# A change to a kernel

A Trainium2 kernel in raw Bass. Each change is traced through the code before it is run; then its result is given, and at the end why.

## The inputs

The reference program's inputs, by name, type and shape:

~~~text
x: float32 [4, 512, 512]
fside_BxS2xS2_0: float32 [4, 512, 512]
ctx_1024: float32 [4, 512, 256]
L0_attn_w_qa: float32 [512, 384]
L0_attn_q_norm_w: float32 [384]
L0_attn_w_qb: float32 [384, 3072]
L0_attn_w_kva: float32 [512, 192]
L0_attn_kv_norm_w: float32 [128]
L0_attn_w_kvb: float32 [128, 4096]
L0_attn_w_o: float32 [2048, 512]
L0_ffn_router_w: float32 [8, 512]
L0_ffn_w1: float32 [8, 512, 128]
L0_ffn_w2: float32 [8, 128, 512]
L0_ffn_w3: float32 [8, 512, 128]
~~~

## The kernel

This version passes the check below. Parts that the changes do not touch are left out, as marked.

~~~python
import concourse.bass as bass
from concourse import mybir
from contextlib import ExitStack
import math
B, L, D = 4, 512, 512
P = 128
TB = L // P
NT = B * TB
DC = D // P
H, DN, DR, DV = 16, 128, 64, 128
QL, KVL = 384, 128
QC = QL // P
AW = QL + KVL + DR
NPAIR = B * H // 2
# ... lines 15 to 20 left out
def decoder_layer(nc, x, fside, ctxw, w_qa, q_norm_w, w_qb, w_kva, kv_norm_w, w_kvb, w_o,
# ... lines 22 to 24 left out
    RMAX = bass.bass_isa.ReduceOp.max
    es = ExitStack()
    def sem(name):
        return es.enter_context(nc.semaphore(name))
    def at(t, off, n):
        return t[:, off:off + n] if isinstance(off, int) else t[:, bass.ds(off, n)]
    x1_dram = nc.dram_tensor("x_after_attention", (B, L, D), fp32, kind="Internal").ap()
    with es:
        ident16 = es.enter_context(nc.sbuf_tensor("ident16", [P, P], fp16))
# ... lines 34 to 40 stand in the diff
        amax = scal[:, 8:13]
        amx = scal[:, 13:18]
        ainv = scal[:, 18:23]
        uk = scal[:, 23:24]
        sc_exp = scal[:, 24:25]
        sc_y = scal[:, 25:26]
        sc_kr = scal[:, 26:27]
        ua2 = scal[:, 27:29]
# ... lines 49 to 54 stand in the diff
        place = [0]
        def take(cols, dt=fp32):
            words = cols if dt in (fp32, u32) else (cols + 1) // 2
            a = arena[:, place[0]:place[0] + words]
            place[0] += words
# ... lines 60 to 62 left out
        WQ = take(2 * QC * H * DN, fp16)
        WR = take(2 * QC * H * DR, fp16)
        early_free = place[0]
        WO = take(2 * H * D, fp16)
# ... lines 67 to 69 left out
        CT_N, CN_N, KR_N = 2 * (QC + 1) * L, 2 * TB * KVL, 3 * L
# ... lines 71 to 76 left out
        XA = take(TB * D)
# ... lines 78 to 83 left out
        XT = take(D)
# ... lines 85 to 104 left out
        SO = arena[:, early_free:early_free + H * D]
        place[0] = fixed
        SB = take(QC * H * (DN + DR))
        SK = take(H * (DN + DV))
        HB = take(2 * 2 * QC * DN, fp16)
# ... lines 110 to 113 left out
        HO = take(2 * 2 * D, fp16)
        HBT = take(2 * 2 * QC * P, fp16)
        HKT = take(2 * 2 * 2 * P, fp16)
        assert place[0] <= prepared
        const_made = sem("const_made")
        tab_in = sem("tab_in")
        wa_in, wb_in, wk_in, wo_in, nw_in = (sem(n) for n in ("wa_in", "wb_in", "wk_in", "wo_in", "nw_in"))
        normed = sem("normed")
# ... lines 122 to 127 stand in the diff
        hw_qh, hw_ql, hw_oh, hw_ol = sem("hw_qh"), sem("hw_ql"), sem("hw_oh"), sem("hw_ol")
        dve_set = sem("dve_set")
        xt_in, ln_stat, ln_agg, ln_var, ln_rstd, xn_made, xn_hi, xn_lo = (
            sem(n) for n in ("xt_in", "ln_stat", "ln_agg", "ln_var", "ln_rstd", "xn_made", "xn_hi", "xn_lo"))
        xn_t, xn_te, qa_mm, kv_mm, sq_done, sv_made, srq_made = (
            sem(n) for n in ("xn_t", "xn_te", "qa_mm", "kv_mm", "sq_done", "sv_made", "srq_made"))
        cf_made, ch_hi, ch_lo, kr_own, kr_made, cn_made, ct_t, kr_t, ct_te, kr_te = (
            sem(n) for n in ("cf_made", "ch_hi", "ch_lo", "kr_own", "kr_made", "cn_made", "ct_t", "kr_t", "ct_te", "kr_te"))
        srq_pow = sem("srq_pow")
        s_mm, s_max, s_bias, s_exp, s_rc, s_hi, s_lo, pt_t, pt_te = (
            sem(n) for n in ("s_mm", "s_max", "s_bias", "s_exp", "s_rc", "s_hi", "s_lo", "pt_t", "pt_te"))
        s_r4 = sem("s_r4")
        pv_mm, o_hi, o_lo, qn_mm, qn_hi, qn_lo = (sem(n) for n in ("pv_mm", "o_hi", "o_lo", "qn_mm", "qn_hi", "qn_lo"))
        r_mm, r_rot, r_sum, r_hi, r_split, r_th, r_tl, r_teh, r_tel = (
            sem(n) for n in ("r_mm", "r_rot", "r_sum", "r_hi", "r_split", "r_th", "r_tl", "r_teh", "r_tel"))
        y_mm, y_added, xa_in, xa_out = sem("y_mm"), sem("y_added"), sem("xa_in"), sem("xa_out")
        TRI = ((0, 0), (0, 1), (1, 0))
        S_BANKS, T_BANK, O_BANK, Y_BANK, Q_BANK, R_BANK, P_BANK = (0, 1), 2, 3, 4, 5, 6, 7
# ... lines 146 to 151 left out
        def rows_of(par, first, n, rows, tile):
            v = at(arena16, place_of(par) + first, n).rearrange("p (a q) -> p a q", a=rows)
            return v[:, :, tile * P:(tile + 1) * P] if isinstance(tile, int) else v[:, :, bass.ds(tile * P, P)]
        def part_ct(par, tile):
            return rows_of(par, 0, CT_N, 2 * (QC + 1), tile)
# ... lines 157 to 160 left out
        def ct(par, hl, chunk, tok, n):
            return at(arena16, place_of(par) + ((hl * 4 + chunk) * L + tok), n)
        def cn(par, hl, tile):
            return at(arena16, place_of(par) + (CT_N + (hl * TB + tile) * P), P)
        def kr(par, kind, tok, n):
            return at(arena16, place_of(par) + (CT_N + CN_N + kind * L + tok), n)
        def wq(hl, chunk, head):
            return at(WQ, (hl * QC + chunk) * H * DN + head * DN, DN)
        def wr(hl, chunk, pair):
            return at(WR, (hl * QC + chunk) * H * DR + pair * 2 * DR, 2 * DR)
        def wo(hl, head):
            return at(WO, head * (2 * D) + hl * D, D)
        def ot(gpar, hl, head, tok, n):
            return at(OT, gpar * (2 * GH * L) + head * L + (hl * GH) * L + tok, n)
        def qn(h, hl, tok, n):
            return QN[:, (h * 2 + hl) * L + tok:(h * 2 + hl) * L + tok + n]
        def qr(par, kind, tok, n):
            return QR[:, (par * 3 + kind) * L + tok:(par * 3 + kind) * L + tok + n]
        def pt(hp, hl, kt, q, n):
            o = ((hp * 2 + hl) * TB + kt) * L + q
            return PT[:, o:o + n]
        def walk(eng, pair):
# ... lines 183 to 188 left out
            with eng.Fori(3, 12) as d:
# ... lines 190 to 192 left out
            with eng.Fori(12, 15) as d:
# ... lines 194 to 202 left out
        XALL_AT = XA_AT - (B - 1) * TB * D
        XALL = arena[:, XALL_AT:XALL_AT + NT * D]
        place[0] = 0
        WF = [take(TB * D) for _ in range(2)]
        WC = [take(TB * INNER) for _ in range(2)]
# ... lines 208 to 212 left out
        NX = [take(TB * D) for _ in range(2)]
        HF = [take(TB * D) for _ in range(2)]
        WSB = [take(D) for _ in range(1)]
        assert place[0] <= XALL_AT
        place[0] = XALL_AT + NT * D
        ones = take(P)
        SG = [take(TB * INNER) for _ in range(2)]
        AG = [take(TB * INNER) for _ in range(2)]
# ... lines 221 to 226 left out
        RT = take(DC * E)
        sm = [take(100) for _ in range(2)]
        AMT = [t[:, 0:32] for t in sm]
        AM = [t[:, 32:40] for t in sm]
        SS, RS = [t[:, 40:44] for t in sm], [t[:, 44:48] for t in sm]
        XM, WM = [t[:, 48:52] for t in sm], [t[:, 52:56] for t in sm]
        IV = [t[:, 56:60] for t in sm]
        q6, qmv, qcar = sm[0][:, 60:84], sm[1][:, 60:68], sm[1][:, 68:69]
        qeps, qrs = sm[1][:, 70:74], sm[1][:, 74:78]
        place[0] = moe
        MXT = take(D)
        XT32, XTB = take(D), take(D, bf16)
        MSG = take(E * FF)
        MH = take(E * FF, bf16)
        MHT = take(E * FF, bf16)
        ms = take(100)
# ... lines 243 to 246 left out
        (wf_in, wc_in, w1_in, w3_in, w2_in, rw_in, w_cast) = (
            sem(n) for n in ("wf_in", "wc_in", "w1_in", "w3_in", "w2_in", "rw_in", "w_cast"))
        x_in = [sem(f"x_in{b}") for b in range(B - 1)]
        late_const = sem("late_const")
        q_stat, q_agg, q_var, q_rstd, q_norm = (sem(n) for n in ("q_stat", "q_agg", "q_var", "q_rstd", "q_norm"))
        c_t, c_max, c_own, c_pow, c_diag, c_bc = (sem(n) for n in ("c_t", "c_max", "c_own", "c_pow", "c_diag", "c_bc"))
        x_q, x_t, x_te, w_q, w_t, w_te = (sem(n) for n in ("x_q", "x_t", "x_te", "w_q", "w_t", "w_te"))
        qx_r, qw_r, v_diag, v_bc, v_own, l_mm, l_out = (
            sem(n) for n in ("qx_r", "qw_r", "v_diag", "v_bc", "v_own", "l_mm", "l_out"))
        w_row, s_row, w_scaled, qx_c, qw_c, x_own, w_own = (
            sem(n) for n in ("w_row", "s_row", "w_scaled", "qx_c", "qw_c", "x_own", "w_own"))
        act_s, act_m, wsb_made, x2_made = sem("act_s"), sem("act_m"), sem("wsb_made"), sem("x2_made")
        rt_t, rt_made = sem("rt_t"), sem("rt_made")
        m_stat, m_agg, m_var, m_rstd, m_norm, m_t, m_t32, m_tb = (
            sem(n) for n in ("m_stat", "m_agg", "m_var", "m_rstd", "m_norm", "m_t", "m_t32", "m_tb"))
        m_sc, m_own, m_dz, m_ez, m_w = (sem(n) for n in ("m_sc", "m_own", "m_dz", "m_ez", "m_w"))
        m_x, m_silu, m_h, m_ht, m_hte, m_y, m_out, y_out = (
            sem(n) for n in ("m_x", "m_silu", "m_h", "m_ht", "m_hte", "m_y", "m_out", "y_out"))
        LIN = ((D, 0), (INNER, 1))
        def batch_of(r, u):
            return (r * 2 + (u + B - 1)) & (B - 1)
        def layer_of(r, l, u):
            return r * 4 + (l * 2 + u)
        def xall(n):
            return at(XALL, n * D, D)
        def later_sync(sp):
# ... lines 273 to 280 left out
            for l in range(2):
                for u in range(2):
                    load_weights(u, l, batch_of(0, u))
# ... lines 284 to 287 left out
            for b in range(B - 1):
                sp.dma_start(at(XALL, b * TB * D, TB * D).rearrange("p (t n) -> p t n", t=TB),
# ... lines 290 to 296 left out
            for l in range(2):
                for u in range(2):
                    load_weights(u, l, batch_of(1, u), layer_of(0, l, u))
            with sp.Fori(0, NT) as n:
                sp.wait_ge(m_out, n + 1)
                sp.dma_start(out.rearrange("b l n -> (b l) n")[bass.ds(n * P, P), :], xall(n)).then_inc(y_out, 16)
            sp.wait_ge(y_out, 16 * NT)
        def later_pool(pool):
            pool.wait_ge(y_added, NPAIR)
            pool.memset(ones, 1.0).then_inc(late_const, 1)
            with pool.Fori(0, B // 2) as r:
                for u in range(2):
                    pool.wait_ge(q_var, r * 2 + u + 1)
                    pool.tensor_tensor(qrs, qeps, half, ALU.pow).then_inc(q_rstd, 1)
                for wid, l in LIN:
                    nc_ = wid // P
                    for u in range(2):
                        pool.wait_ge(c_max, layer_of(r, l, u) + 1)
                        pool.tensor_tensor(SS[u][:, 0:nc_], AM[u][:, 0:nc_], phalf[:, 0:nc_], ALU.pow).then_inc(c_pow, 1)
                    for u in range(2):
                        li = layer_of(r, l, u)
                        W = WF[u] if l == 0 else WC[u]
                        pool.wait_ge(s_row, li + 1)
                        for t in range(TB):
# ... lines 321 to 326 stand in the diff
                                pool.wait_ge(act_s, (r * 2 + u) * TB + t + 1)
                                pool.tensor_tensor(AG[u][:, t * INNER:(t + 1) * INNER],
                                                   SG[u][:, t * INNER:(t + 1) * INNER],
                                                   HF[u][:, t * D + INNER:(t + 1) * D], ALU.mult).then_inc(act_m, 1)
            pool.wait_ge(l_out, B * 2 * TB)
# ... lines 332 to 342 stand in the diff
            act.wait_ge(w1_in, DC * 16)
            act.activation(W1B, W1S, ACT.Copy).then_inc(w_cast, 1)
            act.wait_ge(w3_in, DC * 16)
            act.activation(W3B, W3S, ACT.Copy).then_inc(w_cast, 1)
            def quantised(r, l, u, kind):
                wid, li = LIN[l][0], layer_of(r, l, u)
# ... lines 349 to 351 left out
                rows = (NX[u] if l == 0 else AG[u]) if kind == 0 else HF[u]
# ... lines 353 to 361 left out
            def silu(r, u):
                for t in range(TB):
                    act.wait_ge(l_out, layer_of(r, 0, u) * TB + t + 1)
                    act.activation(SG[u][:, t * INNER:(t + 1) * INNER], HF[u][:, t * D:t * D + INNER], ACT.Silu)\
                        .then_inc(act_s, 1)
            with act.Fori(0, B // 2) as r:
                for l in range(2):
                    for u in range(2):
                        wid, li = LIN[l][0], layer_of(r, l, u)
# ... lines 371 to 375 left out
                    for u in range(2):
                        act.wait_ge(w_row, layer_of(r, l, u) + 1)
# ... lines 378 to 398 left out
            with act.Fori(1, NT - 1) as n:
# ... lines 400 to 402 left out
            silus(NT - 1)
            evac(NT - 2)
            evac(NT - 1)
        def later_dve(dve):
# ... lines 407 to 414 left out
            def norm_batch(r, u):
                s = r * 2 + u
                X = at(XALL, batch_of(r, u) * TB * D, TB * D)
                for t in range(TB):
                    last = dve.bn_stats(q6[:, 6 * t:6 * t + 6], xall(batch_of(r, u) * TB + t))
# ... lines 420 to 426 left out
                dve.tensor_scalar(qeps, qmv.rearrange("p (t a) -> p t a", a=2)[:, :, 1], 1e-5, None, ALU.add)\
                    .then_inc(q_var, 1)
                dve.wait_ge(q_rstd, s + 1)
                for t in range(TB):
                    dve.tensor_scalar(NX[u][:, t * D:(t + 1) * D], xall(batch_of(r, u) * TB + t),
                                      qmv[:, 2 * t:2 * t + 1], qrs[:, t:t + 1], ALU.subtract, ALU.mult)\
                        .then_inc(q_norm, 1)
            def scales(r, l, u):
                wid, li = LIN[l][0], layer_of(r, l, u)
# ... lines 436 to 438 left out
                for t in range(2 * TB):
                    a = (TB + t if t < TB else t - TB) * 4
                    dve.wait_ge(c_t, li * 2 * TB + t + 1)
                    dve.tensor_reduce(AMT[u][:, a:a + c], banks[4 * u + t % 2][:, 0:wid].rearrange("p (c q) -> p c q", c=c),
                                      AX.X, ALU.max, apply_absolute_value=True).then_inc(c_bc, 1)
                dve.wait_ge(c_bc, li * 2 * TB + 2 * TB)
                for k in range(2):
                    last = dve.tensor_reduce(am[:, 4 * k:4 * k + c],
                                             AMT[u][:, 16 * k:16 * k + 16].rearrange("p (t c) -> p c t", c=4)[:, 0:c],
                                             AX.X, ALU.max)
# ... lines 449 to 460 left out
            def quantise(r, l, u, kind):
                wid, li = LIN[l][0], layer_of(r, l, u)
                vlink = chain(*((x_own, w_own)[kind], li, (4, 3)[kind]))
                src = (NX[u] if l == 0 else AG[u]) if kind == 0 else (WF[u] if l == 0 else WC[u])
                dst, sc, made = ((src, XM[u], x_q), (HF[u], WM[u], w_q))[kind]
                m3 = src.rearrange("p (t n) -> p t n", t=TB)
# ... lines 467 to 475 left out
                vlink(dve.tensor_reduce(sc, d3[:, :, 0:wid], AX.X, ALU.max, apply_absolute_value=True))
                vlink(dve.tensor_scalar(sc, sc, 1e-6, 1.0 / QMAX, ALU.max, ALU.mult))
                vlink(dve.reciprocal(iv, sc))
                for t in range(TB):
                    dve.tensor_scalar(d3[:, t, 0:wid], d3[:, t, 0:wid], iv[:, t:t + 1], ROUND,
                                      ALU.mult, ALU.add).then_inc(made, 1)
# ... lines 482 to 486 left out
            def clip(r, l, u, kind):
                wid, li = LIN[l][0], layer_of(r, l, u)
# ... lines 489 to 492 left out
            def outputs(r, l, u):
                li = layer_of(r, l, u)
                dve.wait_ge(wsb_made, li + 1)
                dve.wait_ge(qw_r, li * TB + TB)
                for t in range(TB):
                    dve.wait_ge(l_mm, li * TB + t + 1)
# ... lines 499 to 505 stand in the diff
            dve.wait_ge(late_const, 1)
            with dve.Fori(0, B // 2) as r:
                for u in range(2):
                    if u == 1:
                        for b in range(B - 1):
                            dve.wait_ge(x_in[b], 16)
                    norm_batch(r, u)
                for l in range(2):
# ... lines 514 to 517 left out
                    clip(r, l, 0, 0)
                    quantise(r, l, 0, 1)
                    clip(r, l, 1, 0)
                    quantise(r, l, 1, 1)
                    clip(r, l, 0, 1)
                    clip(r, l, 1, 1)
# ... lines 524 to 540 stand in the diff
                link(dve.tensor_copy(SCO, banks[1][:, 0:E]))
                dve.memset(mcar2, 0.0)
                link(dve.max(MX, SCO))
                dve.tensor_tensor(DZ, MX[:, 1:2], MX[:, 0:1], ALU.subtract).then_inc(m_dz, 1)
                link(dve.max_index(IX, MX, SCO))
                link(dve.tensor_copy(IXF, IX))
                dve.wait_ge(m_ez, n + 1)
                link(dve.tensor_scalar(DEN, EZ, 1.0, None, ALU.add))
                link(dve.reciprocal(P1, DEN))
                link(dve.tensor_tensor(P2, P1, EZ, ALU.mult))
                dve.tensor_scalar(WV, IOTA, IXF[:, 0:1], P1, ALU.is_equal, ALU.mult)
                dve.tensor_scalar(WV2, IOTA, IXF[:, 1:2], P2, ALU.is_equal, ALU.mult).then_inc(m_w, 1)
                dve.wait_ge(m_w, 2 * n + 1)
                dve.tensor_tensor(WV, WV, WV2, ALU.add).then_inc(m_w, 1)
            def gate(n):
                dve.wait_ge(m_silu, n + 1)
                dve.wait_ge(m_w, 2 * n + 2)
                if not (isinstance(n, int) and n == 0):
                    dve.wait_ge(m_ht, n)
                for e in range(E):
                    o = (e % 4) * FF
                    last = dve.scalar_tensor_tensor(out=MH[:, e * FF:(e + 1) * FF],
                                                    in0=banks[4 + e // 4][:, o:o + FF], scalar=WV[:, e:e + 1],
                                                    in1=MSG[:, e * FF:(e + 1) * FF], op0=ALU.mult, op1=ALU.mult)
                last.then_inc(m_h, 1)
            def add_out(n):
                dve.wait_ge(m_y, n + 1)
                dve.tensor_tensor(xall(n), banks[7][:, :], xall(n), ALU.add).then_inc(m_out, 1)
            dve.wait_ge(late_const, 2)
            dve.wait_ge(rt_t, 1)
            dve.tensor_copy(RT, banks[7][:, 0:DC * E]).then_inc(rt_made, 1)
            norm(0)
# ... lines 573 to 584 stand in the diff
        def later_pe(pe):
            def channels(r, l, u):
                wid, li = LIN[l][0], layer_of(r, l, u)
                W, src = (WF[u], NX[u]) if l == 0 else (WC[u], AG[u])
                pe.wait_ge(wf_in if l == 0 else wc_in, 32 * r + 32)
                if l == 1:
                    pe.wait_ge(l_out, (li - 1) * TB)
                for t in range(2 * TB):
# ... lines 593 to 596 left out
                    for q in range(wid // P):
                        a = (W if t < TB else src)[:, (t % TB) * wid + q * P:(t % TB) * wid + (q + 1) * P]
                        last = pe.transpose(banks[4 * u + t % 2][:, q * P:(q + 1) * P], a, identf[:, :])
                    last.then_inc(c_t, 1)
            def spread(r, l, u):
                wid, li = LIN[l][0], layer_of(r, l, u)
# ... lines 603 to 606 left out
            def quantised_t(r, l, u, kind):
                wid, li = LIN[l][0], layer_of(r, l, u)
# ... lines 609 to 620 left out
            def layer(r, l, u):
                c, li = LIN[l][0] // P, layer_of(r, l, u)
# ... lines 623 to 625 left out
                for t in range(TB):
                    if t >= 2:
                        pe.wait_ge(l_out, li * TB + t - 1)
# ... lines 629 to 633 left out
            with pe.Fori(0, B // 2) as r:
# ... lines 635 to 645 left out
            pe.wait_ge(x2_made, B)
# ... lines 647 to 651 left out
            def front(n):
                pe.wait_ge(m_norm, n + 1)
                if not (isinstance(n, int) and n == 0):
                    pe.wait_ge(m_t32, n)
                for q in range(DC):
                    last = pe.transpose(banks[0][:, q * P:(q + 1) * P], MXT[:, q * P:(q + 1) * P], identf[:, :])
                last.then_inc(m_t, 1)
            def router(n):
                pe.wait_ge(m_t32, n + 1)
                for q in range(DC):
                    last = pe.matmul(banks[1][:, 0:E], XT32[:, q * P:(q + 1) * P], RT[:, q * E:(q + 1) * E],
                                     start=(q == 0), stop=(q == DC - 1))
                last.then_inc(m_sc, 1)
            def up(n):
                pe.wait_ge(m_tb, n + 1)
                if not (isinstance(n, int) and n == 0):
                    pe.wait_ge(m_h, n)
# ... lines 669 to 693 left out
            with pe.Fori(1, NT - 1) as n:
# ... lines 695 to 699 left out
            up(NT - 1)
            hidden_t(NT - 2)
            down(NT - 2)
            hidden_t(NT - 1)
            down(NT - 1)
        block = es.enter_context(nc.Block())
        @block.sync
        def _(sp):
            def load_xa(b):
                src = x[b] if isinstance(b, int) else x[bass.ds(b, 1)].rearrange("a l n -> (a l) n")
                sp.dma_start(XA.rearrange("p (t n) -> p t n", t=TB),
                             src.rearrange("(t p) n -> p t n", p=P)).then_inc(xa_in, 16)
# ... lines 712 to 720 left out
            sp.dma_start(SB.rearrange("p (c n) -> p c n", c=QC),
                         w_qb.rearrange("(c p) n -> p c n", p=P)).then_inc(wb_in, 16)
            sp.dma_start(SO.rearrange("p (h n) -> p h n", h=H),
                         w_o.rearrange("(h p) n -> p h n", p=P)).then_inc(wo_in, 16)
            def load_xt(n):
# ... lines 726 to 728 left out
                src = xf[n * P:(n + 1) * P, :] if isinstance(n, int) else xf[bass.ds(n * P, P), :]
                sp.dma_start(XT, src).then_inc(xt_in, 16)
            def store_xa(b):
                sp.wait_ge(y_added, 8 * b + 8)
                dst = x1_dram[b] if isinstance(b, int) else x1_dram[bass.ds(b, 1)].rearrange("a l n -> (a l) n")
# ... lines 734 to 738 left out
            with sp.Fori(1, 3) as b:
# ... lines 740 to 749 left out
        def _(pool):
            pool.memset(half, -0.5).then_inc(const_made, 1)
# ... lines 752 to 763 left out
            def prep_rstd(n):
                pool.wait_ge(ln_var, n + 1)
                pool.tensor_tensor(rstd, veps, half[:, 0:1], ALU.pow).then_inc(ln_rstd, 1)
            def prep_norm(n):
                pool.wait_ge(sv_made, n + 1)
                pool.tensor_tensor(srq, sv, half[:, 0:2], ALU.pow).then_inc(srq_pow, 1)
# ... lines 770 to 773 left out
            def rope_sum(i):
                pool.wait_ge(r_rot, i + 1)
                pool.tensor_tensor(RT1, RT1, RT2, ALU.add).then_inc(r_sum, 1)
            def rope_split(i):
                pool.wait_ge(r_hi, i + 1)
                v = RH.rearrange("p (a k d) -> p a k d", k=2, d=DR)
                pool.tensor_tensor(RL.rearrange("p (a d) -> p a d", d=DR),
                                   RT1.rearrange("p (a d) -> p a d", d=DR), v[:, :, 0, :], ALU.subtract)\
# ... lines 782 to 795 left out
            prep_rstd(0)
            pool.wait_ge(amax_done, 1)
            pool.partition_all_reduce(amx[:, 0:3], amax[:, 0:3], P, RMAX).then_inc(amax_all, 1)
            for n in range(TB):
                if n + 1 < TB:
                    prep_rstd(n + 1)
# ... lines 802 to 807 stand in the diff
            later_pool(pool)
        @block.scalar
        def _(act):
            act.preload_act_table_set("exp_and_others")
            def split_head(h, hp):
                if not (isinstance(h, int) and h < 2):
                    act.wait_ge(hw_t, 2 * h - 2)
                B3 = SB.rearrange("p (c h n) -> p c h n", c=QC, h=H)
                src = B3[:, :, h:h + 1, :] if isinstance(h, int) else B3[:, :, bass.ds(h, 1), :]
                src = src.rearrange("p c a n -> p c (a n)")
                act.activation(HB[:, hp * 768:hp * 768 + 384].rearrange("p (c n) -> p c n", c=QC),
                               src[:, :, 0:DN], ACT.Copy, scale=ainv[:, 3:4])
                R3 = WR[:, 0:QC * H * DR].rearrange("p (c n) -> p c n", c=QC)
                dst = R3[:, :, h * DR:(h + 1) * DR] if isinstance(h, int) else R3[:, :, bass.ds(h * DR, DR)]
                act.activation(dst, src[:, :, DN:DN + DR], ACT.Copy, scale=ainv[:, 3:4])
                for kv in range(2):
                    last = act.activation(HK[:, hp * 512 + kv * 256:hp * 512 + kv * 256 + P],
                                          at(SK, h * 256 + kv * P, P), ACT.Copy, scale=ainv[:, 1 + kv:2 + kv])
                last.then_inc(hw_hi, 1)
            def split_out(h, hp):
                if not (isinstance(h, int) and h < 2):
                    act.wait_ge(hw_o, h - 1)
                act.activation(HO[:, hp * 1024:hp * 1024 + D], at(SO, h * D, D), ACT.Copy,
                               scale=ainv[:, 4:5]).then_inc(ho_hi, 1)
# ... lines 832 to 834 left out
            def head_products(h, hp):
                act.wait_ge(hw_q, h + 1)
                q3 = WQ[:, 0:QC * H * DN].rearrange("p (c n) -> p c n", c=QC)
                act.activation(q3[:, :, bass.ds(h * DN, DN)], banks[2 + 4 * hp][:, 0:384].rearrange("p (c n) -> p c n", c=QC),
# ... lines 839 to 841 left out
            def all_heads():
                act.wait_ge(units, 2)
                split_head(0, 0)
                split_head(1, 1)
                split_out(0, 0)
                split_out(1, 1)
                transposed(0, 0)
                with act.Fori(0, H // 2 - 1) as hh:
                    for hp in range(2):
                        transposed(hh * 2 + (hp + 1), 1 - hp)
                        split_head(hh * 2 + (hp + 2), hp)
                        head_products(hh * 2 + hp, hp)
                        split_out(hh * 2 + (hp + 2), hp)
                with act.Fori(H // 2 - 1, H // 2) as hh:
                    transposed(hh * 2 + 1, 1)
                    head_products(hh * 2, 0)
                    head_products(hh * 2 + 1, 1)
# ... lines 859 to 892 left out
            def pt_evac(i, g):
# ... lines 894 to 899 left out
                src = bank16[T_BANK].rearrange("p (l k q) -> p l k q", l=2, k=TB)
                act.activation(dst[:, :, 0:k + 1, k * P:(k + 1) * P], src[:, :, 0:k + 1, :],
# ... lines 902 to 948 left out
            act.wait_ge(units, 1)
            act.activation(WA[:, 0:DC * AW], SA, ACT.Copy, scale=ainv[:, 0:1]).then_inc(wa_hi, 1)
            prep_te(0, T_BANK)
            for n in range(TB):
# ... lines 953 to 959 left out
                if n < QC:
                    act.wait_ge(wb_in, 16)
                    act.wait_ge(nw_in, 32)
                    w = SB[:, n * 3072:(n + 1) * 3072]
# ... lines 964 to 974 left out
        def _(dve):
# ... lines 976 to 980 left out
            def units_of_latents():
                dve.wait_ge(amax_all, 1)
                own(dve.tensor_scalar(amx[:, 0:3], amx[:, 0:3], 1e-30, None, ALU.max))
                own(dve.reciprocal(ainv[:, 0:3], amx[:, 0:3]))
                own(dve.tensor_tensor(uk, amx[:, 0:1], amx[:, 1:2], ALU.max))
                own(dve.reciprocal(ainv[:, 1:2], uk))
                own(dve.tensor_scalar(sc_kr, ainv[:, 1:2], amx[:, 0:1], None, ALU.mult))
                own(dve.tensor_scalar(ua2[:, 0:1], amx[:, 0:1], amx[:, 0:1], 1.0 / QL, ALU.mult, ALU.mult))
                dve.tensor_scalar(ua2[:, 1:2], amx[:, 0:1], amx[:, 0:1], 1.0 / KVL, ALU.mult, ALU.mult)\
                    .then_inc(units, 1)
                dve.wait_ge(units, 1)
                dve.wait_ge(wa_hi, 1)
                dve.scalar_tensor_tensor(out=WA[:, DC * AW:2 * DC * AW], in0=SA, scalar=ainv[:, 0:1],
                                         in1=WA[:, 0:DC * AW], op0=ALU.mult, op1=ALU.subtract).then_inc(wa_lo, 1)
            def units_of_heads():
                dve.wait_ge(amax_all, 2)
                own(dve.tensor_scalar(amx[:, 3:5], amx[:, 3:5], 1e-30, None, ALU.max))
                own(dve.reciprocal(ainv[:, 3:5], amx[:, 3:5]))
                own(dve.tensor_scalar(sc_exp, uk, amx[:, 3:4], 1.0 / math.sqrt(DN + DR), ALU.mult, ALU.mult))
                dve.tensor_scalar(sc_y, amx[:, 2:3], amx[:, 4:5], 1.0 / PSCALE, ALU.mult, ALU.mult).then_inc(units, 1)
            def split_head(h, hp):
                dve.wait_ge(hw_hi, h + 1)
                B3 = SB.rearrange("p (c h n) -> p c h n", c=QC, h=H)
                src = B3[:, :, h:h + 1, :] if isinstance(h, int) else B3[:, :, bass.ds(h, 1), :]
                src = src.rearrange("p c a n -> p c (a n)")
# ... lines 1006 to 1027 stand in the diff
            def head_products(h, hp):
                dve.wait_ge(hw_qh, h + 1)
                q3 = WQ[:, 0:QC * H * DN].rearrange("p (c n) -> p c n", c=QC)
                q3l = WQ[:, QC * H * DN:].rearrange("p (c n) -> p c n", c=QC)
                dve.tensor_tensor(q3l[:, :, bass.ds(h * DN, DN)], banks[2 + 4 * hp][:, 0:384].rearrange("p (c n) -> p c n", c=QC),
                                  q3[:, :, bass.ds(h * DN, DN)], ALU.subtract).then_inc(hw_ql, 1)
                dve.wait_ge(hw_oh, h + 1)
                dve.tensor_tensor(wo(1, h), banks[3 + 4 * hp][:, :], wo(0, h), ALU.subtract).then_inc(hw_ol, 1)
            def all_heads():
# ... lines 1037 to 1051 stand in the diff
                    head_products(hh * 2 + 1, 1)
            def prep_ln(n):
                if isinstance(n, int) and n < TB:
                    dve.wait_ge(xa_in, 16)
                    src = XA[:, n * D:(n + 1) * D]
                else:
                    dve.wait_ge(xt_in, 16 * (n - TB) + 16)
                    src = XT
                dve.bn_stats(st6, src).then_inc(ln_stat, 1)
# ... lines 1061 to 1064 left out
                dve.tensor_scalar(veps, mv[:, 1:2], 1e-5, None, ALU.add).then_inc(ln_var, 1)
            def prep_xn(n):
                dve.wait_ge(ln_rstd, n + 1)
                src = XA[:, n * D:(n + 1) * D] if isinstance(n, int) and n < TB else XT
                dve.tensor_scalar(XN, src, mv[:, 0:1], rstd, ALU.subtract, ALU.mult).then_inc(xn_made, 1)
            def prep_lo(n):
                dve.wait_ge(xn_hi, n + 1)
                dve.tensor_tensor(XH[:, D:2 * D], XN, XH[:, 0:D], ALU.subtract).then_inc(xn_lo, 1)
            def prep_var(n):
                dve.wait_ge(sq_done, n + 1)
                dve.tensor_scalar(sv[:, 0:1], ssq[:, 0:1], ua2[:, 0:1], 1e-6, ALU.mult, ALU.add)
                dve.tensor_scalar(sv[:, 1:2], ssq[:, 1:2], ua2[:, 1:2], 1e-6, ALU.mult, ALU.add).then_inc(sv_made, 1)
# ... lines 1077 to 1079 left out
            def prep_rope(n, tile):
                ps = banks[Y_BANK]
                dve.wait_ge(sq_done, n + 1)
                cos = at(ROPE, tile * 2 * DR, DR)
                sin0 = at(ROPE, (TB + tile) * 2 * DR, DR // 2)
                sin1 = at(ROPE, (TB + tile) * 2 * DR + DR // 2, DR // 2)
# ... lines 1086 to 1090 left out
            def prep_rope_sum(n):
                dve.wait_ge(kr_own, 4 * n + 1)
                dve.tensor_tensor(KF[:, 0:DR], KF[:, 0:DR], KF[:, DR:2 * DR], ALU.add).then_inc(kr_own, 1)
# ... lines 1094 to 1100 left out
                dve.tensor_tensor(KN[:, DR:P], KF[:, DR:2 * DR], KN[:, 0:DR], ALU.subtract).then_inc(kr_made, 1)
            def prep_split(n):
# ... lines 1103 to 1108 left out
                dve.tensor_tensor(CH[:, 512:1024], CF, CH[:, 0:512], ALU.subtract).then_inc(ch_lo, 1)
# ... lines 1110 to 1116 left out
            def row_max(G, g):
                n = ((g & 3) + 1) * P
                dve.wait_ge(s_mm, G + 1)
                dve.tensor_reduce(NEGM[:, g % 2:g % 2 + 1], banks[S_BANKS[g % 2]][:, 0:n], AX.X, ALU.max,
                                  negate=True).then_inc(s_max, 1)
            def normalise(G, g):
# ... lines 1123 to 1134 left out
                dve.scalar_tensor_tensor(out=lo, in0=p, scalar=R4[:, k:k + 1], in1=hi, op0=ALU.mult,
                                         op1=ALU.subtract).then_inc(s_lo, 1)
            def out_lo(Hd, gpar, slot):
                dve.wait_ge(o_hi, Hd + 1)
                dve.tensor_tensor(ot(gpar, 1, slot, 0, L), banks[O_BANK][:, :], ot(gpar, 0, slot, 0, L),
                                  ALU.subtract).then_inc(o_lo, 1)
            def qn_lo_(Hd, h):
                dve.wait_ge(qn_hi, Hd + 1)
                dve.tensor_tensor(qn(h, 1, 0, L), banks[Q_BANK][:, :], qn(h, 0, 0, L), ALU.subtract).then_inc(qn_lo, 1)
# ... lines 1144 to 1161 left out
            def add_y(q):
                dve.wait_ge(y_mm, q + 1)
                dve.wait_ge(xa_in, 16 * (q >> 3) + 16)
                xa = at(XA, (q & 3) * D, D)
                dve.scalar_tensor_tensor(out=xa, in0=banks[Y_BANK][:, :], scalar=sc_y, in1=xa, op0=ALU.mult,
                                         op1=ALU.add).then_inc(y_added, 1)
# ... lines 1168 to 1210 left out
            def largest(dst, src):
                return dve.tensor_reduce(dst, src, AX.X, ALU.max, apply_absolute_value=True)
# ... lines 1213 to 1220 left out
            k3 = SK.rearrange("p (h n) -> p h n", h=H)
            dve.tensor_reduce(amax[:, 1:2], k3[:, :, 0:DN], AX.XY, ALU.max, apply_absolute_value=True)
            dve.tensor_reduce(amax[:, 2:3], k3[:, :, DN:DN + DV], AX.XY, ALU.max, apply_absolute_value=True)\
# ... lines 1224 to 1226 left out
            for n in range(TB):
# ... lines 1228 to 1237 left out
                if n >= 1:
                    dve.wait_ge(normed, n)
                    last = largest(amaxq[:, n - 1:n], SB[:, (n - 1) * 3072:n * 3072])
# ... lines 1241 to 1243 left out
            largest(amax[:, 4:5], SO).then_inc(amax_done, 1)
# ... lines 1245 to 1257 left out
        def _(pe):
# ... lines 1259 to 1272 left out
            def multiply_head(h, hp):
# ... lines 1274 to 1284 left out
                pe.wait_ge(ho_lo, h + 1)
                for n, (a, b) in enumerate(TRI):
                    last = pe.matmul(banks[3 + 4 * hp][:, :], kt[:, (2 + a) * P:(3 + a) * P],
                                     HO[:, (hp * 2 + b) * D:(hp * 2 + b + 1) * D], start=(n == 0), stop=(n == 2))
                last.then_inc(hw_o, 1)
            def all_heads():
# ... lines 1291 to 1294 left out
                with pe.Fori(1, H // 2 - 1) as hh:
                    for hp in range(2):
                        transpose_head(hh * 2 + (hp + 1), 1 - hp)
                        multiply_head(hh * 2 + hp, hp)
                with pe.Fori(H // 2 - 1, H // 2) as hh:
                    transpose_head(hh * 2 + 1, 1)
                    multiply_head(hh * 2, 0)
                    multiply_head(hh * 2 + 1, 1)
# ... lines 1303 to 1330 left out
            def rope_mm(i, prep=None):
# ... lines 1332 to 1337 left out
                for t in range(TB):
                    k = 0
                    for c in range(QC):
                        for a, b in TRI:
                            last = pe.matmul(banks[R_BANK][:, t * P:(t + 1) * P], ct(bp, a, c, t * P, P),
                                             wr(b, c, i & 7), start=(k == 0), stop=(k == 3 * QC - 1))
# ... lines 1344 to 1362 left out
            def nope_mm(i, h):
# ... lines 1364 to 1369 left out
                for c in range(QC):
                    for a, b in TRI:
                        last = pe.matmul(banks[Q_BANK][:, :], wq(a, c, (i & 7) * 2 + h), ct(bp, b, c, 0, L),
                                         start=(k == 0), stop=(k == 3 * QC - 1))
                        k += 1
                last.then_inc(qn_mm, 1)
            def scores(i, j, g):
# ... lines 1377 to 1387 left out
                pe.matmul(bank[:, 0:n], qn(h, 0, q, P), ct(bp, 0, QC, 0, n), start=True, stop=False)
                pe.matmul(bank[:, 0:n], qn(h, 0, q, P), ct(bp, 1, QC, 0, n), start=False, stop=False)
                pe.matmul(bank[:, 0:n], qn(h, 1, q, P), ct(bp, 0, QC, 0, n), start=False, stop=False)
# ... lines 1391 to 1393 left out
            def probs_t(i, g):
# ... lines 1395 to 1398 left out
                for hl in range(2):
                    for kt in range(k + 1):
                        o = (g % 2) * 1024 + hl * L + kt * P
                        last = pe.transpose(bank16[T_BANK][:, (hl * 4 + kt) * P:(hl * 4 + kt + 1) * P], PH[:, o:o + P],
# ... lines 1403 to 1472 left out
                    pe.wait_ge(kr_te, n)
                prep_t2(n, None, O_BANK)
                if n + 1 < TB:
                    prep_mm(n + 1)
            all_heads()
# ... lines 1478 to 1483 stand in the diff
            nope_mm(0, 0)
            walk(pe, pair)
            for g in (6, 7):
                probs_t(NPAIR - 1, g)
            values(NPAIR - 1, 1)
# ... lines 1489 to 1523 left out
~~~

## The check

Each version is built for the chip and then run in the instruction-level simulator with its race detector on. The run must end, and the outputs must be finite and agree with the reference within bounds. A version can fail by a data race, a semaphore race, a deadlock, NaN or inf, wrong values, a read of memory that it has not written, or a refusal by the build. The simulator fills memory that was never written with NaN and refuses most reads of bytes that still belong to an earlier tile.

## Change 1, to the kernel above

~~~diff
--- before.py
+++ after.py
@@ -34,7 +34,7 @@
         identb = es.enter_context(nc.sbuf_tensor("identb", [P, P], bf16))
         identf = es.enter_context(nc.sbuf_tensor("identf", [P, P], fp32))
         maskb = es.enter_context(nc.sbuf_tensor("maskb", [P, P], bf16))
-        scal = es.enter_context(nc.sbuf_tensor("scal", [P, 40], fp32))
+        scal = es.enter_context(nc.sbuf_tensor("scal", [P, 44], fp32))
         banks = [es.enter_context(nc.psum_tensor(f"bank{i}", [P, 512], fp32)) for i in range(8)]
         half = scal[:, 0:4]
         phalf = scal[:, 4:8]
@@ -49,6 +49,7 @@
         eone = scal[:, 29:30]
         zerof = scal[:, 30:31]
         qnw, knw = scal[:, 34:37], scal[:, 37:38]
+        heads_carry = scal[:, 38:42]
         amaxq = scal[:, 31:34]
         ARENA = 52200
         arena = es.enter_context(nc.sbuf_tensor("arena", [P, ARENA], fp32))
@@ -122,6 +123,7 @@
         amax_done, amax_all, units = sem("amax_done"), sem("amax_all"), sem("units")
         wa_hi, wa_lo = sem("wa_hi"), sem("wa_lo")
         hw_hi, hw_lo = sem("hw_hi"), sem("hw_lo")
+        wr_lo = sem("wr_lo")
         ho_hi, ho_lo = sem("ho_hi"), sem("ho_lo")
         hw_t, hw_teb, hw_tek = sem("hw_t"), sem("hw_teb"), sem("hw_tek")
         hw_q, hw_o = sem("hw_q"), sem("hw_o")
@@ -321,6 +323,10 @@
                             last = pool.tensor_tensor(HF[u][:, t * D:t * D + wid], W[:, t * wid:(t + 1) * wid],
                                                       WSB[u][:, 0:wid], ALU.mult)
                         last.then_inc(w_scaled, 1)
+                    if l == 1:
+                        pool.wait_ge(l_out, layer_of(r, 1, 0) * TB + TB)
+                        X = at(XALL, batch_of(r, 0) * TB * D, TB * D)
+                        pool.tensor_tensor(X, X, HF[0], ALU.add).then_inc(x2_made, 1)
                     if l == 0:
                         for u in range(2):
                             for t in range(TB):
@@ -332,11 +338,21 @@
             for e in range(E):
                 last = pool.memset(IOTA[:, e:e + 1], float(e))
             last.then_inc(late_const, 1)
-            with pool.Fori(0, NT) as n:
+            def rstd_of(n):
                 pool.wait_ge(m_var, n + 1)
                 pool.tensor_tensor(mrs, meps, half[:, 0:1], ALU.pow).then_inc(m_rstd, 1)
+            def second(n):
                 pool.wait_ge(m_dz, n + 1)
                 pool.tensor_tensor(EZ, eone, DZ, ALU.pow).then_inc(m_ez, 1)
+            rstd_of(0)
+            second(0)
+            rstd_of(1)
+            rstd_of(2)
+            second(1)
+            with pool.Fori(1, NT - 2) as n:
+                rstd_of(n + 2)
+                second(n + 1)
+            second(NT - 1)
         def later_act(act):
             act.preload_act_table_set("silu_and_others")
             act.wait_ge(y_added, NPAIR)
@@ -499,7 +515,7 @@
                     dve.scalar_tensor_tensor(out=HF[u][:, t * D:(t + 1) * D], in0=banks[4 * u + t % 2][:, :],
                                              scalar=XM[u][:, t:t + 1], in1=WSB[u], op0=ALU.mult,
                                              op1=ALU.mult).then_inc(l_out, 1)
-                if l == 1:
+                if l == 1 and u == 1:
                     dve.wait_ge(l_out, li * TB + TB)
                     X = at(XALL, batch_of(r, u) * TB * D, TB * D)
                     dve.tensor_tensor(X, X, HF[u], ALU.add).then_inc(x2_made, 1)
@@ -524,17 +540,21 @@
                     for u in range(2):
                         outputs(r, l, u)
             dve.wait_ge(x2_made, B)
-            def norm(n):
+            def stats(n):
                 dve.bn_stats(m6, xall(n)).then_inc(m_stat, 1)
                 dve.wait_ge(m_stat, n + 1)
                 dve.memset(mcar, 0.0)
                 dve.bn_aggr(mmv, m6).then_inc(m_agg, 1)
                 dve.wait_ge(m_agg, n + 1)
                 dve.tensor_scalar(meps, mmv[:, 1:2], 1e-5, None, ALU.add).then_inc(m_var, 1)
+            def apply(n):
                 dve.wait_ge(m_rstd, n + 1)
                 if not (isinstance(n, int) and n == 0):
                     dve.wait_ge(m_t, n)
                 dve.tensor_scalar(MXT, xall(n), mmv[:, 0:1], mrs, ALU.subtract, ALU.mult).then_inc(m_norm, 1)
+            def norm(n):
+                stats(n)
+                apply(n)
             def route(n):
                 link = chain(m_own, n, 7)
                 dve.wait_ge(m_sc, n + 1)
@@ -573,12 +593,17 @@
             route(0)
             norm(1)
             gate(0)
+            norm(2)
             route(1)
-            with dve.Fori(1, NT - 1) as n:
-                norm(n + 1)
+            with dve.Fori(1, NT - 2) as n:
                 gate(n)
+                stats(n + 2)
                 add_out(n - 1)
+                apply(n + 2)
                 route(n + 1)
+            gate(NT - 2)
+            add_out(NT - 3)
+            route(NT - 1)
             gate(NT - 1)
             add_out(NT - 2)
             add_out(NT - 1)
@@ -802,6 +827,26 @@
                 prep_norm(n)
             pool.wait_ge(amax_done, 2)
             pool.partition_all_reduce(amx[:, 3:5], amax[:, 3:5], P, RMAX).then_inc(amax_all, 1)
+            def split_rest(h, hp):
+                pool.wait_ge(hw_hi, h + 1)
+                pool.tensor_tensor(heads_carry[:, 2 * hp:2 * hp + 1], half[:, 0:1], half[:, 0:1], ALU.mult)
+                B3 = SB.rearrange("p (c h n) -> p c h n", c=QC, h=H)
+                src = B3[:, :, h:h + 1, :] if isinstance(h, int) else B3[:, :, bass.ds(h, 1), :]
+                src = src.rearrange("p c a n -> p c (a n)")
+                def r3(hl):
+                    w = WR[:, hl * QC * H * DR:(hl + 1) * QC * H * DR].rearrange("p (c n) -> p c n", c=QC)
+                    return w[:, :, h * DR:(h + 1) * DR] if isinstance(h, int) else w[:, :, bass.ds(h * DR, DR)]
+                pool.scalar_tensor_tensor(out=r3(1), in0=src[:, :, DN:DN + DR], scalar=ainv[:, 3:4],
+                                          in1=r3(0), op0=ALU.mult, op1=ALU.subtract).then_inc(wr_lo, 1)
+                pool.wait_ge(ho_hi, h + 1)
+                pool.tensor_tensor(heads_carry[:, 2 * hp + 1:2 * hp + 2], half[:, 0:1], half[:, 0:1], ALU.mult)
+                o = hp * 1024
+                pool.scalar_tensor_tensor(out=HO[:, o + D:o + 2 * D], in0=at(SO, h * D, D), scalar=ainv[:, 4:5],
+                                          in1=HO[:, o:o + D], op0=ALU.mult, op1=ALU.subtract).then_inc(ho_lo, 1)
+            pool.wait_ge(units, 2)
+            with pool.Fori(0, H // 2) as hh:
+                for hp in range(2):
+                    split_rest(hh * 2 + hp, hp)
             rope_sum(0)
             rope_split(0)
             walk(pool, pair)
@@ -1006,22 +1051,12 @@
                 b2 = HB[:, hp * 768:(hp + 1) * 768].rearrange("p (l c n) -> p l c n", l=2, c=QC)
                 dve.scalar_tensor_tensor(out=b2[:, 1], in0=src[:, :, 0:DN], scalar=ainv[:, 3:4],
                                          in1=b2[:, 0], op0=ALU.mult, op1=ALU.subtract)
-                def r3(hl):
-                    w = WR[:, hl * QC * H * DR:(hl + 1) * QC * H * DR].rearrange("p (c n) -> p c n", c=QC)
-                    return w[:, :, h * DR:(h + 1) * DR] if isinstance(h, int) else w[:, :, bass.ds(h * DR, DR)]
-                dve.scalar_tensor_tensor(out=r3(1), in0=src[:, :, DN:DN + DR], scalar=ainv[:, 3:4],
-                                         in1=r3(0), op0=ALU.mult, op1=ALU.subtract)
                 for kv in range(2):
                     o = hp * 512 + kv * 256
                     last = dve.scalar_tensor_tensor(out=HK[:, o + P:o + 2 * P], in0=at(SK, h * 256 + kv * P, P),
                                              scalar=ainv[:, 1 + kv:2 + kv], in1=HK[:, o:o + P],
                                                     op0=ALU.mult, op1=ALU.subtract)
                 last.then_inc(hw_lo, 1)
-            def split_out(h, hp):
-                dve.wait_ge(ho_hi, h + 1)
-                o = hp * 1024
-                dve.scalar_tensor_tensor(out=HO[:, o + D:o + 2 * D], in0=at(SO, h * D, D), scalar=ainv[:, 4:5],
-                                         in1=HO[:, o:o + D], op0=ALU.mult, op1=ALU.subtract).then_inc(ho_lo, 1)
             def transposed(h, hp):
                 dve.wait_ge(hw_t, 2 * h + 1)
                 dve.tensor_copy(HBT[:, hp * 768:(hp + 1) * 768], bank16[4 * hp][:, 0:768]).then_inc(hw_teb, 1)
@@ -1037,15 +1072,12 @@
                 units_of_heads()
                 split_head(0, 0)
                 split_head(1, 1)
-                split_out(0, 0)
-                split_out(1, 1)
                 transposed(0, 0)
                 with dve.Fori(0, H // 2 - 1) as hh:
                     for hp in range(2):
                         transposed(hh * 2 + (hp + 1), 1 - hp)
                         split_head(hh * 2 + (hp + 2), hp)
                         head_products(hh * 2 + hp, hp)
-                        split_out(hh * 2 + (hp + 2), hp)
                 with dve.Fori(H // 2 - 1, H // 2) as hh:
                     transposed(hh * 2 + 1, 1)
                     head_products(hh * 2, 0)
@@ -1478,6 +1510,7 @@
             pe.wait_ge(hw_ql, H)
             pe.wait_ge(hw_ol, H)
             pe.wait_ge(kr_te, TB)
+            pe.wait_ge(wr_lo, H)
             rope_mm(0)
             rope_t_hi(0)
             rope_t_lo(0)
~~~

### Trace

1. The diff in order.
- `scal` grows from 40 to 44 columns; `heads_carry = scal[:, 38:42]`; new semaphore `wr_lo`.
- `later_pool`: at `l == 1`, Pool waits on `l_out` and adds `HF[0]` into XALL, incrementing `x2_made`. The final loop is split into `rstd_of`/`second` and reordered.
- `outputs`: DVE does the residual add only for `u == 1`.
- `norm` is split into `stats`/`apply`. `norm(2)` precedes `route(1)`, and `apply(n + 2)` precedes `route(n + 1)` in the loop, which now ends at NT-3; a tail is added.
- Pool gains `split_rest` (low halves of WR and HO); DVE loses them; PE waits `wr_lo >= H`.

2. `scal`: the old highest named columns are 37:38, so 38:42 is free. Growth is 16 bytes per partition. Each `heads_carry` column is written by Pool before any use, and nothing printed reads it.

3. `split_rest`, inputs. `hw_hi >= h+1` follows ACT's writes of the WR high half for head h, and `units >= 2` covers `ainv[:, 3:5]`. Operands are all SBUF, so Pool's lack of PSUM access is not an issue. The Trainium skill does not say whether Pool takes this three-operand form.

4. HO reuse: can Pool overwrite a low half that PE still reads? For h=2, ACT's `split_out` waits `hw_o >= 1`, so PE has finished head 0. Pool waits `ho_hi >= 3`, behind that. PE's `ho_lo >= h+1` now counts Pool's increments, all from one engine. SO head h shares words with `wo(., h)`, which is written after `hw_o >= h+1`; that follows `ho_lo`, so Pool's SO read is finished.

5. WR low half: 16 increments of `wr_lo` (8 trips, two heads) meet `pe.wait_ge(wr_lo, H)` with H=16, before `rope_mm(0)` reads `wr`. Could Pool block its own producers? It waits only `hw_hi` and `ho_hi`; ACT needs `hw_t` and `hw_o`, and PE's `hw_o` needs `ho_lo` for heads already served. `rope_sum(0)` comes later and needs PE past this point. No cycle appears.

6. The residual add. For r=0, `layer_of(0,1,0)=2`, so the wait is `l_out >= 12`. DVE's increments run in layer order, and 12 is the last tile of l=1, u=0. The batches are 3, 0, 1, 2 for (0,0), (0,1), (1,0), (1,1), so X of batch 3 is not touched by `norm_batch` for r=1. HF[0] is rewritten in r=1 only after DVE has passed `q_rstd`, which Pool raises from an op queued behind the add; Pool is per-Q7 FIFO, and each partition's work stays on one core. `x2_made` totals 2 + 2 = 4 = B, and the printed waits ask for B only.

7. Pool against DVE in the MoE. Pool: rstd 0, second 0, rstd 1, rstd 2, second 1, then (rstd n+2, second n+1) for n=1..NT-3, then second NT-1. DVE: norm 0, route 0, norm 1, gate 0, norm 2, route 1, then (stats n+2, apply n+2, route n+1). With NT=16 the last trip, n=13, gives stats 15 and route 14; the tail gives route 15. The sequences match, with each of 16 tiles once. `mrs` is rewritten after `m_var` n+3, which follows DVE's `apply(n+1)` in its queue.

8. MXT: `apply(n+2)` waits `m_t >= n+2`, meaning `front(n+1)`, which needs `m_norm >= n+2` and `m_t32 >= n+1`. Both precede on the other engines without needing `route(n+1)`. The single MXT buffer is safe and this link makes no cycle.

9. Bank 1 holds the router scores. Writer: `router(n)` has only `pe.wait_ge(m_t32, n + 1)`. Reader: `link(dve.tensor_copy(SCO, banks[1][:, 0:E]))` in `route(n)`. What keeps `router(n+1)` from overwriting bank 1 before `route(n)` copies it? The function holds no wait for DVE. In the old order, `route(0)` preceded `norm(1)`, and trip n's `route(n+1)` preceded the next trip's `norm(n+2)`. PE's `front(n+2)` waits `m_norm >= n+3`, so m_norm → m_t → m_t32 carried the copy's completion to `router(n+2)`.

10. New order, first trips: DVE does `norm(2)`, then `route(1)`. `m_norm` reaches 3 before bank 1 is copied for tile 1. `front(2)` may run, its evacuation raises `m_t32` to 3, and `router(2)` may write bank 1 while `route(1)` has yet to copy. A middle trip, n=5: `apply(7)` raises `m_norm` to 8 before `route(6)`, so `router(7)` has the same freedom.

11. Might another PE wait restore the order? `route(14)` is followed on DVE by `gate(14)`, giving `m_h` = 15. PE first needs `m_h >= 15` in `up(15)`, printed after PE's loop. No router call is printed after that loop, so `router(15)` is issued earlier. `up(14)` asks `m_h >= 14`, from `gate(13)`, which precedes `route(14)` on DVE. The printed epilogue `hidden_t(NT - 2)` shows the loop itself reaches only hidden_t(13), whose data is from `gate(13)`. `add_out` before `route(14)` is 12. So neither the gate nor the output links include the `route(14)` copy.

12. ACT's evacuation lines and the PE loop body are left out. The evacuation has a natural need for XT32 being free, which marks the router's end, not DVE's read. The printed waits give no path from the copy to the next router matmul. The semaphores left alone were placed for the old order. `route(n+1)` itself still waits `m_sc >= n+2`, which orders the read after its own write but not before the next.

13. Consequence: a TensorE write and a VectorE read of one bank with no order. The Trainium skill's PSUM page says accesses by two engines to the same bank and quadrant must be semaphore-guarded, and the chip does not arbitrate. Wrong scores could also follow, but the race detector needs only the missing order.

14. Weighing: the head split, the residual move and the Pool order close. Hoisting `apply(n+2)` above `route(n+1)` removes the only printed write-after-read link on bank 1. The forecast is a data race on `banks[1]`, between `router(n+2)` and the SCO copy in `route(n+1)`. The remaining doubt is a wait in the left-out lines.

Verdict before the run: it fails with a data race (chance of passing: 12 in 100).

### Result

The version was refused by the build.

~~~text
ValueError: I-264: Engine Pool is invalid for TensorScalarPtr instruction. Must be DVE. A scalar_tensor_tensor runs only on the Vector engine (DVE), and the compiler refuses the program. Use nc.vector.scalar_tensor_tensor
  line 1554, in kernel: decoder_layer(nc, *args)
  line 774, in decoder_layer: @block.gpsimd
  line 849, in _: split_rest(hh * 2 + hp, hp)
  line 839, in split_rest: pool.scalar_tensor_tensor(out=r3(1), in0=src[:, :, DN:DN + DR], scalar=ainv[:, 3:4],
~~~

## Trying a fix

I-264 says that Pool may not execute `scalar_tensor_tensor`; only DVE may. Both calls in `split_rest` break that rule: the named `r3(1)` call and the later `HO` call. Step 3 left this legality open. Change 1 set it off by moving DVE's code to Pool. A repair can scale by `ainv` elsewhere and leave Pool a two-operand subtraction. ACT already scales the same source into the high half, so it can then scale `SB` and `SO` in place, behind a self-wait, before `hw_hi` and `ho_hi`; no scratch is needed. The two `heads_carry` writes then serve nothing. Separately, steps 9 and 10 show `banks[1]` unprotected once `apply(n + 2)` precedes `route(n + 1)`; `router(n)` needs `m_dz >= n`, raised after the `SCO` copy of `route(n - 1)`.

~~~diff
--- before.py
+++ after.py
@@ -125,4 +125,5 @@
         hw_hi, hw_lo = sem("hw_hi"), sem("hw_lo")
         wr_lo = sem("wr_lo")
+        hw_own, ho_own = sem("hw_own"), sem("ho_own")
         ho_hi, ho_lo = sem("ho_hi"), sem("ho_lo")
         hw_t, hw_teb, hw_tek = sem("hw_t"), sem("hw_teb"), sem("hw_tek")
@@ -684,4 +685,6 @@
             def router(n):
                 pe.wait_ge(m_t32, n + 1)
+                if not (isinstance(n, int) and n == 0):
+                    pe.wait_ge(m_dz, n)
                 for q in range(DC):
                     last = pe.matmul(banks[1][:, 0:E], XT32[:, q * P:(q + 1) * P], RT[:, q * E:(q + 1) * E],
@@ -830,5 +833,4 @@
             def split_rest(h, hp):
                 pool.wait_ge(hw_hi, h + 1)
-                pool.tensor_tensor(heads_carry[:, 2 * hp:2 * hp + 1], half[:, 0:1], half[:, 0:1], ALU.mult)
                 B3 = SB.rearrange("p (c h n) -> p c h n", c=QC, h=H)
                 src = B3[:, :, h:h + 1, :] if isinstance(h, int) else B3[:, :, bass.ds(h, 1), :]
@@ -837,11 +839,9 @@
                     w = WR[:, hl * QC * H * DR:(hl + 1) * QC * H * DR].rearrange("p (c n) -> p c n", c=QC)
                     return w[:, :, h * DR:(h + 1) * DR] if isinstance(h, int) else w[:, :, bass.ds(h * DR, DR)]
-                pool.scalar_tensor_tensor(out=r3(1), in0=src[:, :, DN:DN + DR], scalar=ainv[:, 3:4],
-                                          in1=r3(0), op0=ALU.mult, op1=ALU.subtract).then_inc(wr_lo, 1)
+                pool.tensor_tensor(r3(1), src[:, :, DN:DN + DR], r3(0), ALU.subtract).then_inc(wr_lo, 1)
                 pool.wait_ge(ho_hi, h + 1)
-                pool.tensor_tensor(heads_carry[:, 2 * hp + 1:2 * hp + 2], half[:, 0:1], half[:, 0:1], ALU.mult)
                 o = hp * 1024
-                pool.scalar_tensor_tensor(out=HO[:, o + D:o + 2 * D], in0=at(SO, h * D, D), scalar=ainv[:, 4:5],
-                                          in1=HO[:, o:o + D], op0=ALU.mult, op1=ALU.subtract).then_inc(ho_lo, 1)
+                pool.tensor_tensor(HO[:, o + D:o + 2 * D], at(SO, h * D, D), HO[:, o:o + D],
+                                   ALU.subtract).then_inc(ho_lo, 1)
             pool.wait_ge(units, 2)
             with pool.Fori(0, H // 2) as hh:
@@ -865,5 +865,7 @@
                 R3 = WR[:, 0:QC * H * DR].rearrange("p (c n) -> p c n", c=QC)
                 dst = R3[:, :, h * DR:(h + 1) * DR] if isinstance(h, int) else R3[:, :, bass.ds(h * DR, DR)]
-                act.activation(dst, src[:, :, DN:DN + DR], ACT.Copy, scale=ainv[:, 3:4])
+                act.activation(dst, src[:, :, DN:DN + DR], ACT.Copy, scale=ainv[:, 3:4]).then_inc(hw_own, 1)
+                act.wait_ge(hw_own, h + 1)
+                act.activation(src[:, :, DN:DN + DR], src[:, :, DN:DN + DR], ACT.Copy, scale=ainv[:, 3:4])
                 for kv in range(2):
                     last = act.activation(HK[:, hp * 512 + kv * 256:hp * 512 + kv * 256 + P],
@@ -874,5 +876,7 @@
                     act.wait_ge(hw_o, h - 1)
                 act.activation(HO[:, hp * 1024:hp * 1024 + D], at(SO, h * D, D), ACT.Copy,
-                               scale=ainv[:, 4:5]).then_inc(ho_hi, 1)
+                               scale=ainv[:, 4:5]).then_inc(ho_own, 1)
+                act.wait_ge(ho_own, h + 1)
+                act.activation(at(SO, h * D, D), at(SO, h * D, D), ACT.Copy, scale=ainv[:, 4:5]).then_inc(ho_hi, 1)
             def transposed(h, hp):
                 act.wait_ge(hw_t, 2 * h + 2)
~~~

Pool keeps both low halves but uses only `tensor_tensor`, an instruction it already runs. Each head is scaled in place once, after its high half is made; `SB` rope columns and `SO` then have only Pool as reader. The `m_dz` wait needs only `route(n - 1)`, whose printed needs come from earlier PE work. Risks are the left-out PE loop, and tiles laid over `SB` that may be written before Pool has read it. Chance of passing: 69 in 100.

The patched version passed the check.

The run confirms that the build accepts `split_rest` written with `tensor_tensor`, and that the whole passes; it was not run on a chip. It does not prove the `m_dz` wait, which no run tested alone. For the check, the patch cures the fault and keeps the low halves on Pool. It holds `router(n)` until the `DZ` subtraction of `route(n - 1)`, which comes after the scores copy, and adds two scalings and two self-waits per head on ACT. Returning both operations to DVE would also satisfy the message, but it would take back the head split.

## Why change 1 failed

The message itself supplies the rule: the engine an instruction is issued on must be one the compiler accepts for it, whatever the schedule, semaphore values or operand placement. In the kernel before the change both operations were on `dve`, the engine that the message names.

On a chip. The build refuses this version, so no program exists and nothing reaches a chip.

The trace in hindsight. Step 3 reached the deciding question, whether Pool takes the three-operand form, and went on as though it did. Step 14 then counted the head split among the places that close, and it was wrong to name a wait in the left-out lines as the remaining doubt, since step 3's question was still open. The operands were checked for memory, but the instruction was not checked for its engine. In the printed code every `scalar_tensor_tensor` before the change is called on `dve`, while Pool's printed compute calls are `memset`, `tensor_tensor` and `partition_all_reduce`. A first use of an instruction on a new engine deserved to stay an open risk of refusal, ranked ahead of any race because a build comes first.

The race of steps 9 to 13 could not be met first, and no run tested it. By the printed waits the finding is likely real, but the PE loop body and ACT's evacuation lines are left out. The patched version closes that path with a wait of `router` on `m_dz`.

To carry over. When a change moves an operation to another engine, check that this engine accepts that very instruction before tracing order. By the message here, a `scalar_tensor_tensor` runs only on DVE, so moving one to Pool is refused at build.
